# A change to a kernel

A Trainium2 kernel in raw Bass. Each change is traced through the code before it is run; then its result is given, and at the end why.

## The inputs

From the reference program:

~~~python
kernel_name = 'mk_macaron_d1_jaxref_r4_0318c1'
_drawn_inputs = setup_inputs
def setup_inputs(seed: int=0):
    np.random.seed(seed)
    _w = jnp.asarray
    def _L0_attn_setup():
        import jax, jax.numpy as jnp
        import numpy as np
        NUM_HEADS = 16
        ROPE_BASE = 10000.0
        QK_GAIN_INIT = 12.0
        EPS = 1e-06
        ROPE_MASK = jnp.asarray(np.tile([1.0, 0.0], NUM_HEADS // 2), dtype=jnp.float32)
        def _rope_cos_sin(seqlen, head_dim, dtype):
            half = head_dim // 2
            inv_freq = ROPE_BASE ** (-jnp.arange(0, half, dtype=jnp.float32) / half)
            theta = jnp.arange(seqlen, dtype=jnp.float32)[:, None] * inv_freq[None, :]
            return (jnp.cos(theta).astype(dtype), jnp.sin(theta).astype(dtype))
        def _apply_rope(t, cos, sin):
            d2 = t.shape[-1] // 2
            t1, t2 = (t[..., :d2], t[..., d2:])
            c = cos[None, :, None, :]
            s = sin[None, :, None, :]
            return jnp.concatenate([t1 * c - t2 * s, t1 * s + t2 * c], axis=-1)
        def _unit_norm(t):
            return t * jax.lax.rsqrt(jnp.sum(t * t, axis=-1, keepdims=True) + EPS)
        key = jax.random.key(seed)
        k0, k1, k2 = jax.random.split(key, 3)
        B, S, Dm = (2, 512, 512)
        x = jax.random.normal(k0, (B, S, Dm), dtype=jnp.float32)
        w_qkv = jax.random.normal(k1, (Dm, 3 * Dm), dtype=jnp.float32) * Dm ** (-0.5)
        w_out = jax.random.normal(k2, (Dm, Dm), dtype=jnp.float32) * Dm ** (-0.5)
        q_gain = jnp.full((NUM_HEADS,), QK_GAIN_INIT, dtype=jnp.float32)
        return {'x': x, 'w_qkv': w_qkv, 'w_out': w_out, 'q_gain': q_gain}
    _L0_attn_in = _L0_attn_setup()
    def _L0_ffn_setup():
        import jax, jax.numpy as jnp
        import numpy as np
        DIM_IN = 512
        DIM_HIDDEN = 2048
        key = jax.random.key(seed)
        k_x, k_g, k_u, k_d = jax.random.split(key, 4)
        s_in = 1.0 / np.sqrt(DIM_IN)
        s_hid = 1.0 / np.sqrt(DIM_HIDDEN)
        x = jax.random.normal(k_x, (4, 512, DIM_IN), dtype=jnp.float32)
        w_gate = jax.random.uniform(k_g, (DIM_HIDDEN, DIM_IN), jnp.float32, -s_in, s_in)
        w_up = jax.random.uniform(k_u, (DIM_HIDDEN, DIM_IN), jnp.float32, -s_in, s_in)
        w_down = jax.random.uniform(k_d, (DIM_IN, DIM_HIDDEN), jnp.float32, -s_hid, s_hid)
        return {'x': x, 'w_gate': w_gate, 'w_up': w_up, 'w_down': w_down}
    _L0_ffn_in = _L0_ffn_setup()
    _d = {'L0_attn_x': _L0_attn_in['x'], 'L0_attn_w_qkv': _L0_attn_in['w_qkv'], 'L0_attn_w_out': _L0_attn_in['w_out'], 'L0_attn_q_gain': _L0_attn_in['q_gain'], 'L0_ffn_w_gate': _L0_ffn_in['w_gate'], 'L0_ffn_w_up': _L0_ffn_in['w_up'], 'L0_ffn_w_down': _L0_ffn_in['w_down']}
    _x0 = _d['L0_attn_x']
    _d['L0_attn_x'] = jax.random.normal(jax.random.fold_in(jax.random.key(seed), 1), (8, 512, 512), dtype=_x0.dtype)
    del _x0
    return _d
def setup_inputs(seed=0):
    import zlib
    import numpy as np
    out = dict(_drawn_inputs(seed))
    spreads = {'L0_attn_q_gain': (12.0, 0.2)}
    factors = {}
    for name, (base, spread) in spreads.items():
        noise = np.random.default_rng([zlib.crc32(name.encode()), seed]).standard_normal(out[name].shape)
        drawn = base * np.exp(spread * noise) if base else spread * noise
        out[name] = jnp.asarray(drawn.astype(out[name].dtype))
    for name, factor in factors.items():
        out[name] = (out[name] * factor).astype(out[name].dtype)
    return out
~~~

## The kernel

This version passes the check below. Parts that the changes do not touch are left out, as marked.

~~~python
import concourse.bass as bass
from concourse import mybir
from concourse.alu_op_type import AluOpType as ALU
ACT = mybir.ActivationFunctionType
AX_X = mybir.AxisListType.X
RMAX = bass.bass_isa.ReduceOp.max
F32, F16, BF16, I32 = mybir.dt.float32, mybir.dt.float16, mybir.dt.bfloat16, mybir.dt.int32
P = 128
B, S, D, H = 8, 512, 512, 16
HD = D // H
HID = 2048
KC = D // P
TT = S // P
HC = HID // P
HH = H // 2
TH = S // 2
# ... lines 17 to 19 left out
VW = 2 * HD + 2
# ... lines 21 to 27 left out
def build(nc, x, w_qkv, w_out, q_gain, w_gate, w_up, w_down, rope, out):
    def sb(name, cols, dt):
        return nc.alloc_sbuf_tensor(name, [P, cols], dt)
    WG = sb("WG", 2 * KC * HID, F16)[:, :].rearrange("p (s k n) -> p s k n", s=2, k=KC)
    WU = sb("WU", 2 * KC * HID, F16)[:, :].rearrange("p (s k n) -> p s k n", s=2, k=KC)
    WD = sb("WD", 2 * HC * D, F16)[:, :].rearrange("p (s k n) -> p s k n", s=2, k=HC)
# ... lines 34 to 41 stand in the diff
    arena = sb("arena", at, F32)
    def words(name, first=0, n=None):
        a, size = place[name]
        n = size - first if n is None else n
        assert first + n <= size
        return arena[:, a + first:a + first + n]
    def halves(name, first=0, n=None):
        return words(name, first, n).bitcast(F16)
# ... lines 50 to 56 stand in the diff
    def YT(b, hf):
        return YT1[b % 2] if hf else YT0
    QT = halves("qt").rearrange("p (h n) -> p h n", h=HH)
    KT = halves("kt").rearrange("p (h n) -> p h n", h=HH)
    V = halves("v").rearrange("p (t h c) -> p t h c", t=TT, h=HH)
    P32 = words("work", 0, SW)
    PHI = halves("work", SW, SW // 2)
    PLO = halves("work", SW + SW // 2, SW // 2)
    Yf = words("work", 2 * SW, TT * P).rearrange("p (t h c) -> p t h c", t=TT, h=GH)
    qs = [words("work", D * i, D) for i in range(2)]
    qn = [words("work", 2 * D + D * i, D) for i in range(2)]
    ropeU = words("work", 4 * D, D // 2)
    ropeV = words("work", 4 * D + D // 2, D // 2)
    STK = halves("work", 5 * D, HH * ST).rearrange("p (h c) -> p h c", h=2 * HH)
    fH = [words("ffn", TH * i, TH) for i in range(2)]
# ... lines 72 to 78 stand in the diff
    RAWO = WQflat[:, 0:KC * D]
    ident = sb("ident", P, F32)
    ident16 = sb("ident16", P, F16)
    identb = sb("identb", P, BF16)
# ... lines 83 to 96 stand in the diff
    gpow = sb("gpow", 3, F32)
    grec = sb("grec", 3, F32)
    gscale = sb("gscale", 3, F32)
    unscale = sb("unscale", 4, F32)
    stat = sb("stat", 6 * TT, F32)
    mv = sb("mv", 2 * TT, F32)
    var2 = sb("var2", TT, F32)
    rstd = sb("rstd", TT, F32)
    mhalf = sb("mhalf", 2 * HH, F32)
    ss = sb("ss", 4 * HH, F32)
    ss2 = sb("ss2", 4 * HH, F32)
    rn = sb("rn", 4 * HH, F32)
    mneg = sb("mneg", TT * HH, F32)
    mst = sb("mst", TT * MR, F16)
    yrec = sb("yrec", GH * TT, F32)
    lnbias = sb("lnbias", 1, F32)
    psum = nc.alloc_psum_tensor("psum", [P, 8 * 512], F32)
    def ps(b, a=0, n=512):
        return psum[:, b * 512 + a:b * 512 + a + n]
    def ps16(b):
        return psum[:, b * 512:(b + 1) * 512].bitcast(F16)
    QSEG = {3: 0, 2: 512, 0: 896, 1: 1024}
    KSEG = {0: 0, 1: 512, 3: 896, 2: 1024}
    QBANKS, KBANKS = ((3,), (2, 0), (1,)), ((0,), (1, 3), (2,))
# ... lines 121 to 127 stand in the diff
        gu_ps tanh_done a_done gated h_hi h_lo down_done dve_chain pool_chain"""
    s = {n: nc.alloc_semaphore(n) for n in names.split()}
    STEPS = 2 * HC
    FFNS = [(0, 0), (1, 0), (0, 1)] + sum(([(b, 0), (b - 1, 1)] for b in range(2, B)), []) + [(B - 1, 1)]
    steps = [(b, f, i) for b, f in FFNS for i in range(STEPS)]
    place_of_step = {step: j for j, step in enumerate(steps)}
    def ffn_units(j):
        n = len(steps)
        down = [("down", j - 2)] if j >= 2 else []
        gate, up = ([[("gate", j)], [("up", j)]] if j < n else ([], []))
        i = steps[j - 2][2] if down else -1
        units = [gate, up, down] if i % HC == 0 else [down, gate, up]
# ... lines 140 to 142 left out
        if down and i % HC == HC - 1:
# ... lines 144 to 147 left out
    def order():
        o = []
        pieces = [piece for j in range(len(steps) + 2) for piece in ffn_units(j)]
        first_piece = {}
        for n, piece in enumerate(pieces):
# ... lines 153 to 192 stand in the diff
                    normalize(at[0] + LOAD, b + 2, 0, (2 * th, 2 * th + 1))
            if True:
                beside()
        def fill(n, light=True):
            if goal["count"] is not None:
                goal["count"] += n
                return
            now = max(at[0], goal["now"])
            goal["now"] = now + (goal["end"] - now) * n / goal["beats"]
# ... lines 202 to 218 stand in the diff
                if t < TT:
# ... lines 220 to 226 stand in the diff
                    fill(ENDS)
# ... lines 228 to 234 stand in the diff
        def maxima(b, hf, h, w):
            put(("scores max", b, hf, h))
            for bank in range(3):
                fill(w, False)
                put(("row max", b, hf, h, bank))
        def heads(b, hf, w):
            for h in range(GH):
# ... lines 242 to 248 stand in the diff
                put(("scores", b, hf, h), ("exp", b, hf, h, 0))
# ... lines 250 to 256 stand in the diff
                    put(("y out", b, hf, h - 1))
                fill(w)
                put(("exp high", b, hf, h, 1))
                if h:
                    put(("y norm", b, hf, h - 1))
                put(("exp low", b, hf, h, 0))
# ... lines 263 to 290 stand in the diff
                put(("out", b, t), ("out residual", b, t))
            fill(1)
            if goal["count"] is None:
                normalize(at[0], b, 2, (0, 1))
            put(("out part", b, TT - 1), ("out", b, TT - 1), ("out residual", b, TT - 1))
        def attention(b):
            for hf in range(2):
# ... lines 298 to 310 stand in the diff
            if at[0] == first_piece[0, 0, STEPS - 8]:
                normalize(at[0], 1, 0, range(TT))
        for b in range(B):
            if b:
                normalize(at[0], b - 1, 2, (2, 3))
            end = first_piece[b + 1, 0, STEPS - LEFT] if b + 1 < B else first_piece[b - 1, 1, STEPS - LEFT]
            goal["count"] = 0
            attention(b)
            goal.update(now=at[0], end=end, beats=goal["count"], count=None)
            attention(b)
        while at[0] < len(pieces):
            if at[0] == first_piece[B - 1, 1, 2]:
                normalize(at[0], B - 1, 2, (2, 3))
# ... lines 324 to 330 stand in the diff
    def xn_of(b, u, t):
        return t % 2 if (b, u) in ((0, 0), (B - 1, 2)) else 0
    def tile_no(b, hf, t):
        return (2 * b + hf) * TT + t
    def head_no(b, hf, h):
        return b * H + hf * HH + h
    def group_no(b, hf, g):
        return head_no(b, hf, g * GH) // GH
    def half_done(b, f, th):
        return ("out_ready" if f else "x1_done"), TT * b + 2 * th + 2
    def run(stages):
        for stage in ORDER:
            if stage[0] in stages:
                stages[stage[0]](*stage[1:])
    with nc.Block() as block:
        @block.sync
        def _(sp):
# ... lines 348 to 354 stand in the diff
                    sp.wait_ge(s["w_tr"], j - 3)
                sp.dma_start(RAW[j % 4], w.rearrange("(i p) d -> p i d", p=P)).then_inc(s[f"raw{j % 4}"], 16)
                if j >= 4:
                    t = j - 4
                    sp.dma_start(RAWD[t], w_down[t * P:(t + 1) * P, :]).then_inc(s["down_in"], 16)
            sp.dma_start(RAWQ, w_qkv.rearrange("(k p) n -> p k n", p=P)).then_inc(s["qkv_in"], 16)
# ... lines 361 to 377 stand in the diff
        def _(pool):
            n = [0]
            def link(ins):
                n[0] += 1
                ins.then_inc(s["pool_pro"], 1)
                pool.wait_ge(s["pool_pro"], n[0])
            for m in (ident, ident16, identb, maskq):
# ... lines 385 to 387 left out
            link(nc.gpsimd.memset(halves("v"), 1.0))
            for m in (ident, ident16, identb):
# ... lines 390 to 395 left out
            def wait(name, k):
                pool.wait_ge(s[name], k)
            turns = [0]
            def stats(b, u, t):
                wait("var_ready", place_of_norm[b, u, t] + 1)
                nc.gpsimd.tensor_tensor(rstd[:, t:t + 1], var2[:, t:t + 1], mhalf[:, 0:1], ALU.pow).then_inc(s["rstd_ready"], 1)
            def qkv_out(b, hf, t):
                c = slice(16 * (t % 2), 16 * (t % 2) + 16)
                wait("ssq_ready", tile_no(b, hf, t) + 1)
                nc.gpsimd.tensor_tensor(rn[:, c], ss2[:, c], mhalf[:, :], ALU.pow).then_inc(s["r_ready"], 1)
            def rotate(b, hf, t):
# ... lines 407 to 416 left out
                nc.gpsimd.tensor_tensor(W[:, :, hw:HD], ev[:, :, 0:hw], table(HD + hw, hw), ALU.mult).then_inc(s["pool_chain"], 1)
# ... lines 418 to 433 left out
            def pickers(*_):
                wait("wd_lo", 4)
# ... lines 436 to 441 left out
                nc.gpsimd.affine_select(out=krv, in_=krv, compare_op=ALU.is_ge, fill=0.0, base=1,
                                        pattern=[[0, 2], [2, GH], [0, S]], channel_multiplier=-1).then_inc(s["sel_done"], 1)
# ... lines 444 to 446 left out
        def _(act):
            def scale_rows(j):
                act.wait_ge(s["wsent"], j + 1)
                for i in range(4):
                    c, r = 4 * j + i, RAW[j % 4][:, i, :]
                    ins = nc.scalar.activation(r, r, ACT.Copy, scale=wscale[:, c:c + 1])
                ins.then_inc(s["wscaled"], 1)
            scale_rows(0)
            for j in range(8):
# ... lines 456 to 459 left out
                for k in range(KC):
                    nc.scalar.activation(W[:, 0, k, (j % 4) * 512:(j % 4 + 1) * 512], ps((j % 2) * 4 + k), ACT.Copy).then_inc(s["w_hi"], 1)
            act.wait_ge(s["scales"], 1)
            for q in range(4):
                nc.scalar.activation(WD[:, 0, 4 * q:4 * q + 4, :], WD32[:, 2048 * q:2048 * (q + 1)].rearrange("p (k n) -> p k n", n=D),
                                     ACT.Copy, scale=gscale[:, 0:1]).then_inc(s["wd_hi"], 1)
# ... lines 466 to 477 stand in the diff
                if t >= 2:
                    wait("st_lo", i - 1)
                nc.scalar.activation(qn[b2], ps(0), ACT.Square, scale=unscale[:, 1:2]).then_inc(s["sq_done"], 1)
                nc.scalar.activation(qs[b2], ps(0), ACT.Copy, scale=unscale[:, 1:2]).then_inc(s["qs_done"], 1)
            def v_out(b, hf, t):
                wait("v_ps", tile_no(b, hf, t) + 1)
                nc.scalar.activation(V[:, t, :, HD:2 * HD], ps(1, 0, 256).rearrange("p (h c) -> p h c", c=HD),
                                     ACT.Copy, scale=2.0 ** -17).then_inc(s["vhi_done"], 1)
            def stack(b, hf, t):
# ... lines 487 to 491 left out
                nc.scalar.activation(STK[:, :, 0:HD], q3, ACT.Copy)
                nc.scalar.activation(STK[:, 0:HH, HD:2 * HD], q3[:, 0:HH, :], ACT.Copy)
                nc.scalar.activation(STK[:, HH:2 * HH, 2 * HD:ST], q3[:, HH:2 * HH, :], ACT.Copy).then_inc(s["st_hi"], 1)
            def stack_out(b, hf, t):
                wait("qt_ps", tile_no(b, hf, t) + 1)
                nc.scalar.activation(QT[0:ST, :, t * P:(t + 1) * P], ps16(2)[0:ST, :].rearrange("p (h n) -> p h n", h=HH),
                                     ACT.Copy).then_inc(s["qt_ev"], 1)
            def max_rows(b, hf, g):
                wait("mt_ps", group_no(b, hf, g) + 1)
                nc.scalar.activation(QT[ST:ST + MR, g * GH, :], ps16(3)[ST:ST + MR, 0:S], ACT.Copy).then_inc(s["mt_copied"], 1)
            def exp(b, hf, h, m):
# ... lines 503 to 506 left out
                nc.scalar.activation(P32[:, c], ps(0, 0, SW)[:, c], ACT.Exp, bias=lnbias[:, 0:1], scale=hscale[:, c1:c1 + 1]).then_inc(s["exp_done"], 1)
            def exp_high(b, hf, h, m):
# ... lines 509 to 512 left out
                nc.scalar.activation(PHI[:, c], P32[:, c], ACT.Copy).then_inc(s["phi_done"], 1)
            def y_turn(b, hf, g):
                wait("yt_ps", group_no(b, hf, g) + 1)
                nc.scalar.activation(YT(b, hf)[:, 0, g, :], ps(3), ACT.Copy).then_inc(s["yt_hi"], 1)
            def gated(j):
                c = steps[j][2] % HC
                wait("gu_ps", j + 1)
                if j >= 2:
                    wait("h_lo", j - 1)
                nc.scalar.activation(fH[j % 2], ps(4 + j % 2, 0, TH), ACT.Tanh, scale=tscale[:, c:c + 1]).then_inc(s["tanh_done"], 1)
            def parts(j):
# ... lines 524 to 526 left out
                nc.scalar.activation(HP[j % 2][0], fH[j % 2], ACT.Copy).then_inc(s["h_hi"], 1)
            def weights(out_, k):
                if out_:
                    wait("scales", 2)
                    nc.scalar.activation(WO[:, 0], RAWO.rearrange("p (k n) -> p k n", k=KC), ACT.Copy, scale=gscale[:, 2:3]).then_inc(s["pro_hi"], 1)
                else:
                    wait("pro_lo", 1)
                    nc.scalar.activation(WQ[:, 0, k], RAWQ[:, k], ACT.Copy, scale=gscale[:, 1:2]).then_inc(s["pro_hi"], 1)
            run({"split": split, "qk out": qk_out, "v out": v_out, "stack": stack, "stack out": stack_out, "max rows": max_rows,
                 "weights": weights, "exp": exp, "exp high": exp_high, "y turn": y_turn, "gated": gated, "parts": parts})
        @block.vector
        def _(dve):
# ... lines 539 to 541 left out
                n[0] += 1
                ins.then_inc(s["dve_pro"], 1)
                dve.wait_ge(s["dve_pro"], n[0])
            def power_of_two(out, in_):
                link(V_.tensor_scalar(out, in_, LEAST, None, ALU.max))
# ... lines 547 to 553 stand in the diff
            link(V_.tensor_tensor(g4, g0, g3, ALU.mult))
            link(V_.tensor_scalar(hscale[:, :], g2, 2.0 ** -24, None, ALU.mult))
            def w_scales(j):
                c = slice(4 * j, 4 * j + 4)
                dve.wait_ge(s[f"raw{j % 4}"], 16 * (j // 4 + 1))
                link(V_.tensor_reduce(wmax[:, c], RAW[j % 4], AX_X, ALU.max, apply_absolute_value=True))
                power_of_two(wpow[:, c], wmax[:, c])
                link(V_.reciprocal(wrec[:, c], wpow[:, c]))
                V_.tensor_scalar(wscale[:, c], wrec[:, c], 2.0 ** 13, None, ALU.mult).then_inc(s["wsent"], 1)
            w_scales(0)
            w_scales(1)
            for j in range(8):
# ... lines 566 to 568 left out
                for k in range(KC):
                    dve.wait_ge(s["w_hi"], 4 * j + k + 1)
                    c = slice((j % 4) * 512, (j % 4 + 1) * 512)
                    V_.tensor_tensor(W[:, 1, k, c], ps((j % 2) * 4 + k), W[:, 0, k, c], ALU.subtract).then_inc(s["w_lo"], 1)
# ... lines 573 to 575 left out
            for m in range(16):
                q, t = m // 4, m % 4
                dve.wait_ge(s["dn_tr"], m + 1)
                ins = V_.tensor_tensor(WD32v[:, 4 * q:4 * q + 4, t * P:(t + 1) * P], ps(m % 8).rearrange("p (k n) -> p k n", n=P),
# ... lines 580 to 587 left out
            V_.tensor_scalar(gscale[:, 0:1], grec[:, 0:1], 2.0 ** 13, None, ALU.mult).then_inc(s["scales"], 1)
            dve.wait_ge(s["scales"], 1)
            for q in range(4):
                dve.wait_ge(s["wd_hi"], q + 1)
                V_.scalar_tensor_tensor(out=WD[:, 1, 4 * q:4 * q + 4, :].rearrange("p k n -> p (k n)"), in0=WD32[:, 2048 * q:2048 * (q + 1)], scalar=gscale[:, 0:1],
                                        in1=WD[:, 0, 4 * q:4 * q + 4, :].rearrange("p k n -> p (k n)"), op0=ALU.mult, op1=ALU.subtract).then_inc(s["wd_lo"], 1)
            pro_link = link
            links = [0]
            def wait(name, k):
                dve.wait_ge(s[name], k)
            def chained(ins):
                links[0] += 1
                ins.then_inc(s["dve_chain"], 1)
                wait("dve_chain", links[0])
            def stats(b, u, t):
                if u:
                    wait(f"x{u}_done", TT * b + t + 1)
                else:
                    wait(f"x_in{t // 2}", 16 * (b + 1))
                chained(V_.bn_stats(stat[:, 6 * t:6 * t + 6], X[b % 2][:, t, :]))
                chained(V_.bn_aggr(mv[:, 2 * t:2 * t + 2], stat[:, 6 * t:6 * t + 6]))
                V_.tensor_scalar(var2[:, t:t + 1], mv[:, 2 * t + 1:2 * t + 2], LN_EPS, 2.0 ** -18, ALU.add, ALU.mult).then_inc(s["var_ready"], 1)
            xn_reader = [None, None]
            def norm(b, u, t):
                k, i = place_of_norm[b, u, t], xn_of(b, u, t)
# ... lines 613 to 624 stand in the diff
                V_.scalar_tensor_tensor(out=fH[j % 2], in0=fH[j % 2], scalar=1.0, in1=g, op0=ALU.add, op1=ALU.mult).then_inc(s["a_done"], 1)
                wait("a_done", j + 1)
                V_.scalar_tensor_tensor(out=fH[j % 2], in0=fH[j % 2], scalar=2.0 ** -50, in1=u, op0=ALU.mult, op1=ALU.mult).then_inc(s["gated"], 1)
            def parts(j):
                wait("h_hi", j + 1)
                V_.tensor_tensor(HP[j % 2][1], fH[j % 2], HP[j % 2][0], ALU.subtract).then_inc(s["h_lo"], 1)
            def residual(j):
                b, f, i = steps[j]
                wait("down_done", j + 1)
                name, _ = half_done(b, f, i // HC)
                for t in (2 * (i // HC), 2 * (i // HC) + 1):
                    V_.scalar_tensor_tensor(out=X[b % 2][:, t, :], in0=ps(6 + t % 2), scalar=unscale[:, 0:1], in1=X[b % 2][:, t, :],
                                            op0=ALU.mult, op1=ALU.add).then_inc(s[name], 1)
            def qk_out(b, hf, t):
                c = slice(16 * (t % 2), 16 * (t % 2) + 16)
                wait("sq_done", tile_no(b, hf, t) + 1)
                chained(V_.tensor_reduce(ss[:, c], qn[t % 2].rearrange("p (h c) -> p h c", c=HD), AX_X, ALU.add))
                V_.tensor_scalar(ss2[:, c], ss[:, c], QK_EPS, 2.0 ** -24, ALU.add, ALU.mult).then_inc(s["ssq_ready"], 1)
            def v_out(b, hf, t):
                wait("vhi_done", tile_no(b, hf, t) + 1)
                V_.scalar_tensor_tensor(out=V[:, t, :, 0:HD], in0=ps(1, 0, 256).rearrange("p (h c) -> p h c", c=HD), scalar=2.0 ** -17,
                                        in1=V[:, t, :, HD:2 * HD], op0=ALU.mult, op1=ALU.subtract).then_inc(s["vlo_done"], 1)
            def unit(b, hf, t):
# ... lines 648 to 654 stand in the diff
                wait("st_hi", tile_no(b, hf, t) + 1)
                q3 = qn[t % 2].rearrange("p (h c) -> p h c", c=HD)
                V_.tensor_tensor(STK[:, 0:HH, 2 * HD:ST], q3[:, 0:HH, :], STK[:, 0:HH, 0:HD], ALU.subtract)
                V_.tensor_tensor(STK[:, HH:2 * HH, HD:2 * HD], q3[:, HH:2 * HH, :], STK[:, HH:2 * HH, 0:HD], ALU.subtract).then_inc(s["st_lo"], 1)
            def stack_out(b, hf, t):
                wait("kt_ps", tile_no(b, hf, t) + 1)
                V_.tensor_copy(KT[0:ST, :, t * P:(t + 1) * P], ps16(3)[0:ST, :].rearrange("p (h n) -> p h n", h=HH)).then_inc(s["kt_ev"], 1)
            mnegv = mneg[:, :].rearrange("p (t h) -> p t h", t=TT)
            mstv = mst[:, :].rearrange("p (t h c) -> p t h c", t=TT, c=2)
            def row_max(b, hf, h, bank):
                wait("s1_ps", 3 * head_no(b, hf, h) + bank + 1)
                for t in QBANKS[bank]:
                    ins = V_.tensor_reduce(mnegv[:, t, h:h + 1], ps(0, QSEG[t], (t + 1) * P), AX_X, ALU.max, negate=True)
                ins.then_inc(s["smax_done"], 1)
            def maxima(b, hf, g):
# ... lines 670 to 675 left out
                V_.scalar_tensor_tensor(out=mstv[:, :, :, 1], in0=src, scalar=2.0 ** -12, in1=mstv[:, :, :, 0], op0=ALU.mult, op1=ALU.subtract).then_inc(s["mst_done"], 1)
            def max_rows(b, hf, g):
                wait("mt_copied", group_no(b, hf, g) + 1)
                V_.tensor_copy(QT[ST:ST + MR, g * GH + 1:(g + 1) * GH, :],
                               QT[ST:ST + MR, g * GH, :].unsqueeze(1).broadcast_to([MR, GH - 1, S])).then_inc(s["mrow_done"], 1)
            def exp_low(b, hf, h, m):
                k, c = head_no(b, hf, h), PCOLS[m]
                wait("phi_done", 2 * k + m + 1)
                V_.tensor_tensor(PLO[:, c], P32[:, c], PHI[:, c], ALU.subtract).then_inc(s["plo_done"], 1)
# ... lines 685 to 697 left out
            def y_norm(b, hf, h):
                wait("y_read", head_no(b, hf, h) + 1)
                yv, rec = Yf[:, :, h % GH, :], yrec[:, h % GH * TT:(h % GH + 1) * TT]
                V_.tensor_tensor(yv, yv, rec.unsqueeze(2).broadcast_to([P, TT, HD]), ALU.mult).then_inc(s["ynorm_done"], 1)
            def y_turn(b, hf, g):
                wait("yt_hi", group_no(b, hf, g) + 1)
                V_.tensor_tensor(YT(b, hf)[:, 1, g, :], ps(3), YT(b, hf)[:, 0, g, :], ALU.subtract).then_inc(s["yt_lo"], 1)
            def out_residual(b, t):
                wait("op_ps", TT * b + t + 1)
                x_t = X[b % 2][:, t, :]
                V_.scalar_tensor_tensor(out=x_t, in0=ps(t % 3), scalar=unscale[:, 2:3], in1=x_t, op0=ALU.mult, op1=ALU.add).then_inc(s["x2_done"], 1)
            def magnitude(out_, k):
# ... lines 710 to 714 left out
            def scales(*_):
# ... lines 716 to 721 left out
                V_.tensor_scalar(gscale[:, 1:3], grec[:, 1:3], 2.0 ** 13, None, ALU.mult).then_inc(s["scales"], 1)
                wait("scales", 2)
            def weights(out_, k):
                wait("pro_hi", 1 if out_ else k + 2)
                W, raw, c = ((WO, RAWO, 2) if out_ else (WQ[:, :, k:k + 1], RAWQ[:, k], 1))
                V_.scalar_tensor_tensor(out=W[:, 1].rearrange("p k n -> p (k n)"), in0=raw, scalar=gscale[:, c:c + 1],
                                        in1=W[:, 0].rearrange("p k n -> p (k n)"), op0=ALU.mult, op1=ALU.subtract).then_inc(s["pro_lo"], 1)
# ... lines 729 to 733 left out
        def _(pe):
            T_ = nc.tensor
# ... lines 736 to 750 left out
            for m in range(16):
# ... lines 752 to 754 left out
                for i in range(4):
                    ins = T_.transpose(ps(m % 8, i * P, P), RAWD[t][:, (4 * q + i) * P:(4 * q + i + 1) * P], ident[:, :])
                ins.then_inc(s["dn_tr"], 1)
            pe.wait_ge(s["wd_lo"], 4)
            def wait(name, k):
                pe.wait_ge(s[name], k)
            reader = {2: None, 3: None}
            scored = [None]
            def take(bank, *last):
# ... lines 764 to 776 stand in the diff
                for kc in range(KC):
                    ins = three(ps(4 + j % 2, at, TH), lambda q: W[:, q, kc, c * P:(c + 1) * P],
                                lambda q: XT[b % 2][:, q, kc, th * TH:(th + 1) * TH], kc == 0, kc == KC - 1)
                return ins
            def gate(j):
                b, f, i = steps[j]
# ... lines 783 to 789 stand in the diff
            def down(j):
                c = steps[j][2] % HC
                wait("h_lo", j + 1)
                if j and c == 0:
                    b, f, i = steps[j - 1]
                    wait(*half_done(b, f, i // HC))
                for t in range(2):
                    ins = three(ps(6 + t), lambda q: HP[j % 2][q][:, t * P:(t + 1) * P], lambda q: WD[:, q, c, :], c == 0, c == HC - 1)
                ins.then_inc(s["down_done"], 1)
# ... lines 799 to 805 stand in the diff
                elif hf:
                    wait("phi_done", 2 * head_no(b, 1, 0))
                    reader[2] = None
                elif b:
                    wait("x2_done", TT * b)
                if i == 0:
                    wait("pro_lo", 1 + KC)
                    wait("sel_done", 1)
                for kc in range(KC):
                    ins = three(ps(0).rearrange("p (a n) -> p a n", a=2), lambda q: XT[b % 2][:, q, kc, t * P:(t + 1) * P],
                                lambda q: WQ[:, q, kc, 0:2 * D].rearrange("p (a n) -> p a n", a=2)[:, :, hf * 256:(hf + 1) * 256], kc == 0, kc == KC - 1)
                ins.then_inc(s["qk_ps"], 1)
                for kc in range(KC):
                    ins = three(ps(1, 0, 256), lambda q: XT[b % 2][:, q, kc, t * P:(t + 1) * P],
                                lambda q: WQ[:, q, kc, 2 * D + hf * 256:2 * D + (hf + 1) * 256], kc == 0, kc == KC - 1)
                ins.then_inc(s["v_ps"], 1)
            def stack_turn(b, hf, t):
# ... lines 823 to 832 left out
            def bank_free(bank):
                if scored[0]:
                    name, k = scored[0]
                    wait(name, 3 * k + bank + 1 if name == "smax_done" else 2 * k + min(bank, 1) + 1)
            def scores_max(b, hf, h):
# ... lines 838 to 856 left out
            def scores(b, hf, h):
# ... lines 858 to 870 left out
            def values(b, hf, h):
# ... lines 872 to 880 left out
            def y_turn(b, hf, g):
# ... lines 882 to 884 left out
                for t in range(TT):
                    ins = T_.transpose(ps(3, t * P, P), Yf[:, t].rearrange("p h c -> p (h c)"), ident[:, :])
                ins.then_inc(s["yt_ps"], 1)
            def out_chunks(b, t, chunks):
                for kc in chunks:
                    ins = three(ps(t % 3), lambda q: YT(b, kc // 2)[:, q, kc % 2, t * P:(t + 1) * P], lambda q: WO[:, q, kc, :], kc == 0, kc == KC - 1)
                return ins
            def out_part(b, t):
                if t == 3:
                    wait("x2_done", TT * b + 1)
                elif t == 0:
                    wait("yt_lo", group_no(b, 1, 1))
                    wait("phi_done", 2 * head_no(b + 1, 0, 0))
                out_chunks(b, t, range(KC - 1))
            def out_product(b, t):
                wait("yt_lo", group_no(b + 1, 0, 0))
# ... lines 901 to 907 stand in the diff
def rope_table():
    import numpy as np
    half = HD // 2
    freq = np.float32(10000.0) ** (-np.arange(half, dtype=np.float32) / np.float32(half))
    theta = np.arange(S, dtype=np.float32)[:, None] * freq[None, :]
    c, sn = np.cos(theta), np.sin(theta)
    return np.concatenate([c, c, -sn, sn], axis=1).astype(np.float32)
def kernel(**inputs):
# ... lines 916 to 920 left out
    for name in _INS:
        a = np.ascontiguousarray(inputs[name])
        arrays[f"in_{name}"] = a
        args.append(nc.dram_tensor(f"in_{name}", a.shape, F32, kind="ExternalInput").ap())
    arrays["rope_table"] = rope_table()
    args.append(nc.dram_tensor("rope_table", (S, 64), F32, kind="ExternalInput").ap())
    args.append(nc.dram_tensor("out", (B, S, D), F32, kind="ExternalOutput").ap())
# ... lines 928 to 930 left out
~~~

## The check

Each version is built for the chip and then run in the instruction-level simulator with its race detector on. The run must end, and the outputs must be finite and agree with the reference within bounds. A version can fail by a data race, a semaphore race, a deadlock, NaN or inf, wrong values, a read of memory that it has not written, or a refusal by the build. The simulator fills memory that was never written with NaN and refuses most reads of bytes that still belong to an earlier tile.

## Change 1, to the kernel above

~~~diff
--- before.py
+++ after.py
@@ -34,8 +34,8 @@
     WQ = sb("WQ", 2 * KC * 3 * D, F16)[:, :].rearrange("p (s k n) -> p s k n", s=2, k=KC)
     WO = sb("WO", 2 * KC * D, F16)[:, :].rearrange("p (s k n) -> p s k n", s=2, k=KC)
     at, place = 0, {}
-    for name, words in (("xa", TT * D), ("xt", KC * S), ("ffn", 2 * TH + 2 * TH), ("xn", D), ("qt", HH * S // 2),
-                        ("kt", HH * S // 2), ("xb", TT * D), ("v", TT * HH * VW // 2), ("work", 3332),
+    for name, words in (("xa", TT * D), ("xt", KC * S), ("ffn", 2 * TH + 2 * TH), ("xn", D + D // 2), ("qt", HH * S // 2),
+                        ("kt", HH * S // 2), ("xb", TT * D), ("v", TT * HH * VW // 2), ("work", 3336),
                         ("yt", S * 2), ("xt2", KC * S)):
         place[name] = (at, words)
         at += words
@@ -50,7 +50,8 @@
     xa = words("xa").rearrange("p (t d) -> p t d", t=TT)
     xb = words("xb").rearrange("p (t d) -> p t d", t=TT)
     X = [xa, xb]
-    xn = [words("xn"), words("qt", 0, D)]
+    xn = [words(n, D // 2, D) for n in ("xn", "qt")]
+    XH = [halves(n, 0, D).rearrange("p (s d) -> p s d", s=2) for n in ("xn", "qt")]
     XT = [halves(n).rearrange("p (s k n) -> p s k n", s=2, k=KC) for n in ("xt", "xt2")]
     YT0, YT1 = (halves("yt", 0, 2 * S).rearrange("p (s k n) -> p s k n", s=2, k=2),
                 [halves(n, 0, 2 * S).rearrange("p (s k n) -> p s k n", s=2, k=2) for n in ("xt", "xt2")])
@@ -72,7 +73,7 @@
     HP = [[halves("ffn", 2 * TH + TH * q + TH // 2 * i, TH // 2) for q in range(2)] for i in range(2)]
     RAW = [arena[:, 2048 * (i + 1):2048 * (i + 2)].rearrange("p (i d) -> p i d", i=4) for i in range(4)]
     WD32 = arena[:, 2048:2048 + HC * D]
-    assert place["v"][0] >= 2048 + HC * D and at - KC * 3 * D >= place["work"][0]
+    assert place["v"][0] >= 2048 + HC * D and at - KC * 3 * D >= place["work"][0] + 256
     RAWQ = arena[:, at - KC * 3 * D:at].rearrange("p (k n) -> p k n", k=KC)
     WDflat, WQflat = WD.rearrange("p s k n -> p (s k n)").bitcast(F32), WQ.rearrange("p s k n -> p (s k n)").bitcast(F32)
     RAWD = [WDflat[:, HID * i:HID * (i + 1)] for i in range(4)]
@@ -83,14 +84,13 @@
     maskq = sb("maskq", P, BF16)
     ropet = sb("ropet", TT * 64, F32)
     ropev = ropet[:, :].rearrange("p (t c) -> p t c", t=TT)
-    gain = sb("gain", 5 * H, F32)
+    gain = sb("gain", H, F32)
+    pro = words("work", 0, 256)
+    wmax, wpow, wrec, wscale = (pro[:, 32 * i:32 * i + 32] for i in range(4))
+    pgu = pro[:, 128:128 + HC]
+    gains = [pro[:, 144 + H * i:144 + H * (i + 1)] for i in range(4)] + [gain[:, :]]
     hscale = sb("hscale", H, F32)
-    wmax = sb("wmax", 32, F32)
-    wpow = sb("wpow", 32, F32)
-    wrec = sb("wrec", 32, F32)
-    wscale = sb("wscale", 32, F32)
     tscale = sb("tscale", HC, F32)
-    pgu = sb("pgu", HC, F32)
     qmax = sb("qmax", KC, F32)
     gmax = sb("gmax", 3, F32)
     gall = sb("gall", 3, F32)
@@ -121,7 +121,7 @@
     PCOLS = (slice(0, 512), slice(512, SW))
     names = """c_in raw0 raw1 raw2 raw3 down_in qkv_in out_in c_made wscaled wsent w_tr w_hi w_lo
         dn_tr dn_st gmax_in gmax_all scales wd_hi wd_lo sel_done pro_hi pro_lo dve_pro pool_pro
-        x_in0 x_in1 stored0 stored1 x1_done x2_done out_ready var_ready rstd_ready xn_done xt_ps xt_hi xt_lo
+        x_in0 x_in1 stored0 stored1 x1_done x2_done out_ready var_ready rstd_ready xn_done xn_hi xn_lo xt_in
         qk_ps v_ps qs_done sq_done vhi_done vlo_done ssq_ready r_ready qn_done rope_done
         st_hi st_lo qt_ps kt_ps qt_ev kt_ev s1_ps smax_done mst_done mt_ps mt_copied mrow_done
         s2_ps exp_done cut_done phi_done plo_done pv_ps y_read ynorm_done yt_ps yt_hi yt_lo op_ps
@@ -153,40 +153,42 @@
             for name, j in [stage for stage in piece if stage[0] == "gate"]:
                 first_piece[steps[j]] = n
         at, goal, seen = [0], {"count": None}, {}
-        side = []
-        turned, held = [], [False]
+        side, later = [], []
         def put(*stages):
             if goal["count"] is not None:
                 return
             for stage in stages:
                 seen[stage] = at[0]
                 o.append(stage)
-                held[0] = stage[0] == "values" or held[0] and stage[0] != "y out"
         def normalize(after, b, u, tiles):
             stage = {}
             for i, t in enumerate(tiles):
-                for n, name in zip(PACE, ("stats", "norm", "turn", "split")):
-                    stage.setdefault(3 * i + n, []).append((name, b, u, t))
+                for n, name in zip(PACE, ("stats", "norm", "split", "turn")):
+                    stage.setdefault(EACH * i + n, []).append((name, b, u, t))
             for n in range(max(stage) + 1):
-                side.append((after, sorted(stage.get(n, []), key=lambda x: ("split", "turn", "norm", "stats").index(x[0]))))
+                side.append((after, sorted(stage.get(n, []), key=lambda x: ("turn", "split", "norm", "stats").index(x[0]))))
         def beside():
-            if side and at[0] >= side[0][0] and not (held[0] and "turn" in [name for name, *_ in side[0][1]]):
-                _, stages = side.pop(0)
-                put(*stages)
-                turned[:] = [stage for stage in stages if stage[0] == "turn"]
+            if side and at[0] >= side[0][0]:
+                put(*side.pop(0)[1])
         def piece(light=True):
             if at[0] == len(pieces) or goal["count"] is not None:
                 return
             for name, j in [stage for stage in pieces[at[0]] if stage[0] == "gate"]:
                 b, f, i = steps[j]
-                while i % HC == 0 and ("split", b, 2 * f, 2 * (i // HC) + 1) not in seen:
+                while i % HC == 0 and ("turn", b, 2 * f, 2 * (i // HC) + 1) not in seen:
                     _, stages = side.pop(0)
                     put(*stages)
             put(*pieces[at[0]])
             at[0] += 1
+            if later and at[0] >= later[0][0]:
+                put(later.pop(0)[1])
             for name, j in [stage for stage in pieces[at[0] - 1] if stage[0] == "residual"]:
                 b, f, i = steps[j]
                 th = i // HC
+                if f:
+                    put(("store", b, th))
+                    if b + 2 < B:
+                        later.append((at[0] + 3, ("load", b + 2, th)))
                 if f == 0:
                     normalize(at[0] + 1, b, 1, (2 * th, 2 * th + 1))
                 elif b + 2 < B:
@@ -202,17 +204,13 @@
             goal["beats"] -= n
             while at[0] < round(goal["now"]):
                 piece(light)
-        def bank3(*stages):
-            while turned:
-                piece()
-            put(*stages)
         def until(stage):
             while stage not in seen and goal["count"] is None:
                 piece()
         def projections(b, hf):
             for t in range(TT + 1):
                 if t < TT:
-                    until(("split", b, 1, t))
+                    until(("turn", b, 1, t))
                     put(("qkv", b, hf, t))
                 if t:
                     put(("unit", b, hf, t - 1))
@@ -220,7 +218,7 @@
                     put(("qk out", b, hf, t))
                 fill(1)
                 if t == 0 and hf:
-                    bank3(("y turn", b, 0, 1))
+                    put(("y turn", b, 0, 1))
                 if t < TT:
                     put(("v out", b, hf, t))
                 if t == TT:
@@ -228,7 +226,7 @@
                 if t:
                     put(("stack", b, hf, t - 1))
                     fill(2)
-                    bank3(("stack turn", b, hf, t - 1), ("stack out", b, hf, t - 1))
+                    put(("stack turn", b, hf, t - 1), ("stack out", b, hf, t - 1))
                 else:
                     fill(1)
             fill(1)
@@ -242,7 +240,7 @@
                 maxima(b, hf, h, PRELUDE * w)
             put(("maxima", b, hf, 0))
             fill(1)
-            bank3(("max rows", b, hf, 0))
+            put(("max rows", b, hf, 0))
             fill(1)
             put(("max rows copy", b, hf, 0))
             for h in range(HH):
@@ -250,7 +248,7 @@
                 fill(w)
                 put(("exp", b, hf, h, 1))
                 if h:
-                    bank3(("values", b, hf, h - 1))
+                    put(("values", b, hf, h - 1))
                 fill(w)
                 put(("exp high", b, hf, h, 0))
                 if h:
@@ -263,28 +261,28 @@
                 fill(w, False)
                 put(("exp low", b, hf, h, 1))
                 if h == GH:
-                    bank3(("y turn", b, hf, 0))
+                    put(("y turn", b, hf, 0))
                 if h < GH:
                     maxima(b, hf, GH + h, w)
                     if h == GH - 1:
                         put(("maxima", b, hf, 1))
                         fill(1)
-                        bank3(("max rows", b, hf, 1))
+                        put(("max rows", b, hf, 1))
                         fill(1)
                         put(("max rows copy", b, hf, 1))
                 fill(w)
             fill(1)
             if hf == 0:
-                bank3(("values", b, hf, HH - 1))
+                put(("values", b, hf, HH - 1))
                 fill(1)
                 put(("y out", b, hf, HH - 1), ("y norm", b, hf, HH - 1))
         def out(b):
             put(("out part", b, 0))
-            bank3(("values", b, 1, HH - 1))
+            put(("values", b, 1, HH - 1))
             fill(1)
             put(("y out", b, 1, HH - 1), ("y norm", b, 1, HH - 1), ("out part", b, 1))
             fill(1)
-            bank3(("y turn", b, 1, 1))
+            put(("y turn", b, 1, 1))
             put(("out part", b, 2))
             fill(1)
             for t in range(TT - 1):
@@ -298,13 +296,14 @@
                 projections(b, hf)
                 heads(b, hf, SCARCE if b in (0, B - 1) else 1)
             out(b)
-        put(("stats", 0, 0, 0), ("stats", 0, 0, 1), ("norm", 0, 0, 0), ("turn", 0, 0, 0), ("norm", 0, 0, 1), ("split", 0, 0, 0),
-            ("turn", 0, 0, 1), ("split", 0, 0, 1))
+        put(("stats", 0, 0, 0), ("stats", 0, 0, 1), ("norm", 0, 0, 0), ("split", 0, 0, 0), ("turn", 0, 0, 0), ("norm", 0, 0, 1),
+            ("split", 0, 0, 1), ("turn", 0, 0, 1))
+        put(("load second", 1, 0))
         normalize(2, 0, 0, (2, 3))
         late = {4: ("magnitude", 0, 0), 5: ("magnitude", 0, 1), 6: ("magnitude", 0, 2), 7: ("magnitude", 0, 3), 8: ("magnitude", 1, 0),
                 10: ("scales", 0, 0), 11: ("pickers", 0, 0), 12: ("weights", 1, 0), 14: ("weights", 0, 0), 15: ("weights", 0, 1),
                 16: ("weights", 0, 2), 17: ("weights", 0, 3)}
-        while ("split", 0, 1, 1) not in seen or at[0] < first_piece[1, 0, 0] - 12:
+        while ("turn", 0, 1, 1) not in seen or at[0] < first_piece[1, 0, 0] - 12:
             piece()
             if at[0] % 3 == 0 and at[0] // 3 in late:
                 put(late[at[0] // 3])
@@ -324,7 +323,7 @@
             piece()
         assert not side, side
         return o
-    LOAD, LEFT, PACE, PRELUDE, SCARCE, ENDS = 9, 3, (0, 2, 3, 4), 0.4, 0.8, 3
+    LOAD, LEFT, PACE, EACH, PRELUDE, SCARCE, ENDS = 9, 3, (0, 2, 3, 4), 5, 0.4, 0.8, 3
     ORDER = order()
     norms = [stage[1:] for stage in ORDER if stage[0] == "norm"]
     place_of_norm = {norm: k for k, norm in enumerate(norms)}
@@ -348,7 +347,7 @@
             def half_of(batch, th):
                 return batch[th * TH:(th + 1) * TH, :].rearrange("(t p) d -> p t d", p=P)
             sp.dma_start(ropev, rope.rearrange("(t p) c -> p t c", p=P)).then_inc(s["c_in"], 16)
-            sp.dma_start(gain[:, 0:H], q_gain.rearrange("(a n) -> a n", a=1).broadcast_to([P, H])).then_inc(s["c_in"], 16)
+            sp.dma_start(gains[0], q_gain.rearrange("(a n) -> a n", a=1).broadcast_to([P, H])).then_inc(s["c_in"], 16)
             for j in range(8):
                 w = (w_gate if j < 4 else w_up)[(j % 4) * 512:(j % 4 + 1) * 512, :]
                 if j >= 4:
@@ -361,17 +360,25 @@
             sp.dma_start(RAWO.rearrange("p (k n) -> p k n", k=KC), w_out.rearrange("(k p) n -> p k n", p=P)).then_inc(s["out_in"], 16)
             for th in range(2):
                 sp.dma_start(xa[:, 2 * th:2 * th + 2, :], half_of(x[0], th)).then_inc(s[f"x_in{th}"], 16)
-            sp.wait_ge(s["wd_lo"], 4)
-            sp.wait_ge(s["xn_done"], TT)
-            for th in range(2):
-                sp.dma_start(xb[:, 2 * th:2 * th + 2, :], half_of(x[1], th)).then_inc(s[f"x_in{th}"], 16)
-            for b in range(B):
+            def load_second(*_):
+                sp.wait_ge(s["wd_lo"], 4)
                 for th in range(2):
-                    sp.wait_ge(s["out_ready"], TT * b + 2 * th + 2)
-                    sp.dma_start(half_of(out[b], th), X[b % 2][:, 2 * th:2 * th + 2, :]).then_inc(s[f"stored{th}"], 16)
-                    if b + 2 < B:
-                        sp.wait_ge(s[f"stored{th}"], 16 * (b + 1))
-                        sp.dma_start(X[b % 2][:, 2 * th:2 * th + 2, :], half_of(x[b + 2], th)).then_inc(s[f"x_in{th}"], 16)
+                    sp.dma_start(xb[:, 2 * th:2 * th + 2, :], half_of(x[1], th)).then_inc(s[f"x_in{th}"], 16)
+            def turn(b, u, t):
+                sp.wait_ge(s["xn_lo"], place_of_norm[b, u, t] + 1)
+                if u == 0 and b > 1:
+                    sp.wait_ge(s["gu_ps"], place_of_step[b - 2, 1, HC * (t // 2 + 1) - 1] + 1)
+                elif u == 2:
+                    sp.wait_ge(s["op_ps"], TT * (b + 1))
+                sp.dma_start_transpose(XT[b % 2][:, :, :, t * P:(t + 1) * P].rearrange("p s k n -> p (s k) n"),
+                                       XH[xn_of(b, u, t)].rearrange("p s d -> p (s d)")).then_inc(s["xt_in"], 16)
+            def store(b, th):
+                sp.wait_ge(s["out_ready"], TT * b + 2 * th + 2)
+                sp.dma_start(half_of(out[b], th), X[b % 2][:, 2 * th:2 * th + 2, :]).then_inc(s[f"stored{th}"], 16)
+            def load(b, th):
+                sp.wait_ge(s[f"stored{th}"], 16 * (b - 1))
+                sp.dma_start(X[b % 2][:, 2 * th:2 * th + 2, :], half_of(x[b], th)).then_inc(s[f"x_in{th}"], 16)
+            run({"store": store, "load": load, "load second": load_second, "turn": turn})
             for th in range(2):
                 sp.wait_ge(s[f"stored{th}"], 16 * B)
         @block.gpsimd
@@ -466,12 +473,9 @@
             def wait(name, k):
                 act.wait_ge(s[name], k)
             def split(b, u, t):
-                wait("xt_ps", place_of_norm[b, u, t] + 1)
-                if u == 0 and b > 1:
-                    wait("gu_ps", place_of_step[b - 2, 1, HC * (t // 2 + 1) - 1] + 1)
-                elif u == 2:
-                    wait("op_ps", TT * (b + 1))
-                nc.scalar.activation(XT[b % 2][:, 0, :, t * P:(t + 1) * P], ps(3).rearrange("p (k n) -> p k n", k=KC), ACT.Copy).then_inc(s["xt_hi"], 1)
+                wait("xn_done", place_of_norm[b, u, t] + 1)
+                i = xn_of(b, u, t)
+                nc.scalar.activation(XH[i][:, 0], xn[i], ACT.Copy).then_inc(s["xn_hi"], 1)
             def qk_out(b, hf, t):
                 i, b2 = tile_no(b, hf, t), t % 2
                 wait("qk_ps", i + 1)
@@ -547,7 +551,7 @@
                 link(V_.tensor_scalar(out.bitcast(I32), out.bitcast(I32), EXP_BITS, None, ALU.bitwise_and))
             link(V_.memset(lnbias[:, :], 14 * LN2))
             dve.wait_ge(s["c_in"], 32)
-            g0, g1, g2, g3, g4 = (gain[:, i * H:(i + 1) * H] for i in range(5))
+            g0, g1, g2, g3, g4 = gains
             link(V_.tensor_scalar(g1.bitcast(I32), g0.bitcast(I32), 0x7FFFFFFF, None, ALU.bitwise_and))
             power_of_two(g2, g1)
             link(V_.reciprocal(g3, g2))
@@ -613,12 +617,12 @@
                 wait("rstd_ready", k + 1)
                 if xn_reader[i]:
                     wait(*xn_reader[i])
-                xn_reader[i] = "xt_ps", k + 1
+                xn_reader[i] = "xt_in", 16 * (k + 1)
                 V_.tensor_scalar(xn[i], X[b % 2][:, t, :], mv[:, 2 * t:2 * t + 1], rstd[:, t:t + 1], ALU.subtract, ALU.mult).then_inc(s["xn_done"], 1)
             def split(b, u, t):
-                wait("xt_hi", place_of_norm[b, u, t] + 1)
-                xt = XT[b % 2][:, :, :, t * P:(t + 1) * P]
-                V_.tensor_tensor(xt[:, 1], ps(3).rearrange("p (k n) -> p k n", k=KC), xt[:, 0], ALU.subtract).then_inc(s["xt_lo"], 1)
+                wait("xn_hi", place_of_norm[b, u, t] + 1)
+                i = xn_of(b, u, t)
+                V_.tensor_tensor(XH[i][:, 1], xn[i], XH[i][:, 0], ALU.subtract).then_inc(s["xn_lo"], 1)
             def gated(j):
                 g, u = ps(4 + j % 2, 0, TH), ps(4 + j % 2, TH, TH)
                 wait("tanh_done", j + 1)
@@ -648,7 +652,7 @@
                 i, b2 = tile_no(b, hf, t), t % 2
                 wait("r_ready", i + 1)
                 wait("qs_done", i + 1)
-                chained(V_.tensor_tensor(rn[:, 16 * b2:16 * b2 + HH], rn[:, 16 * b2:16 * b2 + HH], gain[:, 4 * H + hf * HH:4 * H + (hf + 1) * HH], ALU.mult))
+                chained(V_.tensor_tensor(rn[:, 16 * b2:16 * b2 + HH], rn[:, 16 * b2:16 * b2 + HH], gain[:, hf * HH:(hf + 1) * HH], ALU.mult))
                 V_.tensor_tensor(qn[b2].rearrange("p (h c) -> p h c", c=HD), qs[b2].rearrange("p (h c) -> p h c", c=HD),
                                  rn[:, 16 * b2:16 * b2 + 16].unsqueeze(2).broadcast_to([P, 2 * HH, HD]), ALU.mult).then_inc(s["qn_done"], 1)
             def stack(b, hf, t):
@@ -764,13 +768,6 @@
                 if reader[bank]:
                     wait(*reader[bank])
                 reader[bank] = last
-            def turn(b, u, t):
-                k, bank = place_of_norm[b, u, t], 3
-                wait("xn_done", k + 1)
-                take(bank, "xt_lo", k + 1)
-                for kc in range(KC):
-                    ins = T_.transpose(ps(bank, kc * P, P), xn[xn_of(b, u, t)][:, kc * P:(kc + 1) * P], ident[:, :])
-                ins.then_inc(s["xt_ps"], 1)
             def half_product(j, W, at):
                 b, _, i = steps[j]
                 th, c = i // HC, i % HC
@@ -783,7 +780,7 @@
                 if j >= 2:
                     wait("gated", j - 1)
                 if i % HC == 0:
-                    wait("xt_lo", place_of_norm[b, 2 * f, 2 * (i // HC) + 1] + 1)
+                    wait("xt_in", 16 * (place_of_norm[b, 2 * f, 2 * (i // HC) + 1] + 1))
                 half_product(j, WG, 0)
             def up(j):
                 half_product(j, WU, TH).then_inc(s["gu_ps"], 1)
@@ -799,7 +796,7 @@
             def qkv(b, hf, t):
                 i = tile_no(b, hf, t)
                 if hf == 0:
-                    wait("xt_lo", place_of_norm[b, 1, t] + 1)
+                    wait("xt_in", 16 * (place_of_norm[b, 1, t] + 1))
                 if t:
                     wait("qs_done", i)
                     wait("vlo_done", i)
@@ -901,7 +898,7 @@
                 out_chunks(b, t, [KC - 1]).then_inc(s["op_ps"], 1)
                 if t == 2:
                     reader[2] = "x2_done", TT * b + 3
-            run({"turn": turn, "gate": gate, "up": up, "down": down, "qkv": qkv, "stack turn": stack_turn, "scores max": scores_max,
+            run({"gate": gate, "up": up, "down": down, "qkv": qkv, "stack turn": stack_turn, "scores max": scores_max,
                  "max rows": max_rows, "scores": scores, "values": values, "y turn": y_turn,
                  "out part": out_part, "out": out_product})
 _INS = ["L0_attn_x", "L0_attn_w_qkv", "L0_attn_w_out", "L0_attn_q_gain", "L0_ffn_w_gate", "L0_ffn_w_up", "L0_ffn_w_down"]
~~~

### Trace

1. The diff in order.
 - Arena: "xn" 512→768 words, "work" 3332→3336; xn moves to words 256..767 of "xn"/"qt"; XH (fp16 hi/lo) takes words 0..511.
 - RAWQ assert gains 256; gains, wmax, wpow, wrec, wscale, pgu move into work words 0..255.
 - Semaphores xt_ps, xt_hi, xt_lo go; xn_hi, xn_lo, xt_in come.
 - order(): stats, norm, split, turn; store, load, load second become stages; bank3 and held go; EACH = 5.
 - SP: DMA transposes into XT, stores and loads in ORDER.
 - ACT/DVE split now SBUF to SBUF; DVE norm waits on xt_in; PE turn goes (PSUM bank 3); gate and qkv wait on xt_in.

2. Arena offsets in words: xa 0, xt 2048, ffn 4096, xn 5120, qt 5888, kt 7936, xb 9984, v 12032 (1056 long), work 13088, yt 16424, xt2 17448, end 19496. WD32 ends at 10240, before v. RAWQ starts at 19496−6144 = 13352, and the assert needs 13088+256 = 13344. It holds, by 8 words.

3. Do the prologue scalars in work collide? gains[0] is loaded by DMA into words 144..159 and DVE waits `c_in` 32 before use. hscale and tscale keep their own tensors, and gains[4] keeps `gain`. The first printed later writer of these words is qk out's `qs` (work 0..511), behind qkv, which waits `pro_lo`; DVE issues that after its prologue. Nothing printed fails.

4. XH against xn. Hi is words 0..255, lo is 256..511, xn is 256..767, so lo overlaps the first half of xn. DVE `V_.tensor_tensor(XH[i][:, 1], xn[i], XH[i][:, 0], ...)` writes element i at byte 1024+2i and reads it at 1024+4i. Writes trail reads in ascending order. The Trainium skill's VectorE page gives tensor_tensor no two-port mode, so the split-in-halves hazard does not arise. The ACT split writes hi only, disjoint from xn, after `xn_done`. Closed.

5. The transpose operands: fp16, source [128, 1024], destination [128, 8, 128] in SBUF, offset t·256 bytes, issued from SP. out[p, s·4+k, n] = in[n, (s·4+k)·128+p], which is the old layout of XT. Type, 16-multiple and alignment rules of the DMA page are met. All transposes are on SP, so one stream only.

6. Overwrites of XT.
 - u=0, b>1 waits gu_ps of (b−2, f=1) for that half, the last readers of those columns.
 - u=1 is behind stats' `x1_done`, hence behind down_done and the gate products on PE.
 - u=2 waits `op_ps` 4(b+1), after the YT1 reads.
 - (1,0,·) writes xt2 over RAWQ, but weights ends near piece 51 and these norms are queued from step 24 of the first FFN; xn_lo comes from DVE after pro_lo.
 - (0,0,·) writes xt over WD32, after DVE's wd_lo.
 No unordered write appears.

7. Loads and stores. load(b) waits stored{th} 16(b−1), with exactly b−1 stores issued on that half by then: b=2 gives 16, b=7 gives 96. load second drops `xn_done`, but xb (9984..12031) meets only the tail of WD32 and of RAW[3], covered by `wd_lo` 4. Stages follow ORDER on SP and each load precedes its stats (3 pieces against LOAD = 9). Turn i sits at slot 5i+4, before norm i+1 at 5i+7, so no cycle is visible.

8. xt_in in the steady state. Buffer 0 alone is used: norm k waits `"xt_in", 16 * k`, set by norm k−1. Turn k needs xn_lo k+1, hence norm k, hence the full count of all previous transposes. One transpose is in flight; every wait is clean there.

9. xt_in where two buffers alternate: `return t % 2 if (b, u) in ((0, 0), (B - 1, 2)) else 0`. First trips: norm 0 in buffer 0, norm 1 in buffer 1. `if xn_reader[i]:` is None for both, so neither waits on xt_in. SP's turn 0 waits xn_lo 1, turn 1 waits xn_lo 2. Does anything make turn 1 wait for turn 0's completion? split 1 waits xn_hi 2, ACT waits xn_done 2, and none of these depends on xt_in. So transposes 0 and 1 may both be in flight, each adding 16 to the same semaphore.

10. Who waits in between? Norm 2 (buffer 0) executes `wait("xt_in", 16)`. That is meant to say transpose 0 has finished reading XH[0]. With both in flight, the value 16 can be composed of parts of both. Does queue order on SP save it? The Trainium skill's DMA page says completion is not FIFO per issuing engine, and that two in-flight DMAs on one semaphore let such a wait pass early; it asks for one semaphore per in-flight slot. If both can still be in flight at that wait, norm 2 could write xn words 256..767, lo included, while transpose 0 still reads.

11. The same question again: norm 3 (buffer 1) waits 32, and PE's `gate` for step 0 waits 32. Norm 4 waits 48. In the last batch (7,2,0) and (7,2,1) use different buffers, so their transposes may overlap.

12. Do the unchanged semaphores allow a looser reading? Elsewhere loads use raw0..raw3, x_in0/x_in1, stored0/stored1: one semaphore per slot, one DMA in flight on each, or a wait for the total (c_in 32). xt_in is the printed one with an intermediate wait while a second DMA can add to it.

13. Weighing. Layout, transposed indices, XT overwrites and deadlock close. What stays open is whether increments of transposes 0 and 1 can both meet the `xt_in` wait of norm 2; such a fault would exist from the first tiles on, by dependence and not by timing. An overwrite of XH[0] would be its consequence. If the detector took SP's transposes to complete in issue order, the version would pass, with that wait as the riskiest line. The forecast is a semaphore race.

Verdict before the run: it fails with a semaphore race (chance of passing: 35 in 100).

### Result

The version failed with a semaphore race.

~~~text
SemaphoreRace: SP (I-80) increments semaphore 127:x_in1 from 16 to 32 and is not ordered after DVE (I-7782)'s wait for it >= 16, which can be met by SP (I-73) (incremented it to 16) and also by this update: on hardware the wait may pass after either.
~~~

## Trying a fix

SP (I-73), the load of x[0]'s second half, raises x_in1 to 16; SP (I-80), load_second's load of x[1]'s second half, raises it to 32. DVE (I-7782) waits for 16 in stats of tile 2 or 3 of (0, 0). "load second" follows only turns 0 and 1, so x_in0's waits are covered. Change 1 dropped `sp.wait_ge(s["xn_done"], TT)`; step 7 looked only at memory, and `wd_lo` orders I-80 after neither that wait nor I-73's completion. SP must wait for x_in1 at 16 first, which cannot block the later turns. Steps 9 to 11 raise a like doubt about `turn`: norm 2 waits for `xt_in` 16, and transposes 0 and 1 both add to it. Each turn k can wait for 16k.

~~~diff
--- before.py
+++ after.py
@@ -363,8 +363,11 @@
             def load_second(*_):
                 sp.wait_ge(s["wd_lo"], 4)
+                sp.wait_ge(s["x_in1"], 16)
                 for th in range(2):
                     sp.dma_start(xb[:, 2 * th:2 * th + 2, :], half_of(x[1], th)).then_inc(s[f"x_in{th}"], 16)
             def turn(b, u, t):
                 sp.wait_ge(s["xn_lo"], place_of_norm[b, u, t] + 1)
+                if place_of_norm[b, u, t]:
+                    sp.wait_ge(s["xt_in"], 16 * place_of_norm[b, u, t])
                 if u == 0 and b > 1:
                     sp.wait_ge(s["gu_ps"], place_of_step[b - 2, 1, HC * (t // 2 + 1) - 1] + 1)
~~~

Both later increments become ordered after the increments that the earlier waits counted. The added waits concern only DMAs that SP has already issued, and turns follow the order of norms, so the counts 16 and 16k are reachable and no cycle arises. No space or total changes. The remaining risk is a fault elsewhere in the new transposes or the reused arena words, which this first report may have hidden. A pass is more likely than not. Chance of passing: 77 in 100.

The patched version passed the check.

The run confirms that the patched version passes the check; it was not run on a chip. The patch cures the race on `x_in1`. No run tested either hunk alone, so the check's need for the `xt_in` wait is not proven. That wait gives up the overlap of transposes where two buffers alternate. Restoring `sp.wait_ge(s["xn_done"], TT)` in `load_second` is another way to mend `x_in1`.

## Why change 1 failed

An increment that a wait did not count is safe if it is ordered after the wait or after the counted increments. Before the change, `xn_done` at `TT` gave the first: four norms done meant that DVE had passed every stats wait of batch 0 on `x_in0` and `x_in1`. By the Trainium skill's DMA page, stats might otherwise read `xa` before it has landed. Whether I-73 could still be in flight after `wd_lo` 4 is not settled by the printed code.

The trace in hindsight. The kind of failure was right, but the message names `x_in1` where the trace blamed `xt_in`. Step 7 met the fault and dropped it: it noted that load second "drops `xn_done`" and tested only memory overlap, never the stats wait on 16.

Step 12 is false where it says that `xt_in` "is the printed one with an intermediate wait while a second DMA can add to it": `x_in1` is another. For `x_in1` no printed wait secures its "one DMA in flight on each" either.

Step 13 is false where it says that the version would pass if the detector took SP's transposes to complete in issue order, since the race on `x_in1` does not depend on them. The doubt of steps 9 to 11 about `xt_in` left out one chain: before norm 2 DVE executes `gated(0)`, which is behind PE's `gate` wait for 32, the total of transposes 0 and 1. The failing run did not report norm 2's wait, and the patched version orders the transposes, so no run shown decides whether the check would have refused it. Step 3 rested partly on omitted lines.

To carry over. When a change removes a wait in front of a DMA, check not only the bytes it overwrites but also whether every earlier wait on the semaphore it increments has been passed by then, or the increments which that wait counts have all arrived.
